# A change to a kernel

A Trainium2 kernel in raw Bass. Each change is traced through the code before it is run; then its result is given, and at the end why.

## The inputs

From the reference program:

~~~python
kernel_name = 'mk_flamingo_gated_d1_seqx_r4_2bcc33'
~~~

The reference program's inputs, by name, type and shape:

~~~text
x: float32 [8, 256, 512]
ctx_2048: float32 [8, 256, 512]
mask_Bx1x2048_fk1: float32 [8, 1, 512]
g_xattn: float32 [1]
g_ffn: float32 [1]
L0_xattn_Wq: float32 [256, 256]
L0_xattn_bq: float32 [256]
L0_xattn_Wk: float32 [256, 256]
L0_xattn_bk: float32 [256]
L0_xattn_Wv: float32 [256, 256]
L0_xattn_bv: float32 [256]
L0_ffn_Wr: float32 [32, 512]
L0_ffn_U: float32 [32, 512, 16]
L0_ffn_V: float32 [32, 16, 512]
L0_ffn_attr: float32 [32, 32]
L0_ffn_Wa: float32 [1, 32]
~~~

## The kernel

This version passes the check below. Parts that the changes do not touch are left out, as marked.

~~~python
import concourse.bass as bass
from concourse import mybir
from contextlib import ExitStack
F32 = mybir.dt.float32
F32R = mybir.dt.float32r
ALU = mybir.AluOpType
ACT = mybir.ActivationFunctionType
AX_X = mybir.AxisListType.X
B, C, T = 8, 256, 512
D = 16
HG = 4
NG = 4
NT = T // 128
NC = C // 128
# ... lines 15 to 36 left out
def build(nc, x, ctx_, mask, mask_cols, mask_quads, g_x, g_f, wqT, wkT, wvT, bq, bk, bv, wu, v2, attr, wa, out):
    with ExitStack() as st_:
# ... lines 39 to 50 left out
        wq_lo, wq_hi = sb("wq_lo", [128, NC, C], F32R), sb("wq_hi", [128, NC, C], F32R)
# ... lines 52 to 75 left out
        xn_hi, xn_lo = sb("xn_hi", [128, NC, T], F32R), sb("xn_lo", [128, NC, T], F32R)
# ... lines 77 to 146 left out
        def parts_of(b, ct, hi, lo, place):
            if isinstance(b, int) and b == 0 and ct == 1:
                return first_second_half[place:place + 2]
# ... lines 150 to 158 left out
        max_banks = st_.enter_context(nc.psum_tensor("max_banks", [128, 3, 512], F32))
        max_bank = [max_banks[:, i] for i in range(3)]
        exp_banks = st_.enter_context(nc.psum_tensor("exp_banks", [128, 2, 512], F32))
        pv_bank = bank("pv_bank")
        pair_banks = st_.enter_context(nc.psum_tensor("pair_banks", [128, 2, 512], F32))
        bankA, bankB = pair_banks[:, 0], pair_banks[:, 1]
# ... lines 165 to 192 left out
        q_proj, k_proj, v_proj = sem("q_proj"), sem("k_proj"), sem("v_proj")
# ... lines 194 to 201 left out
        xn_done, xn_hi_done, ctx_hi_done, h_done = (
            sem(n) for n in ("xn_done", "xn_hi_done", "ctx_hi_done", "h_done"))
        q_biased, k_biased, q_hi_done, k_hi_done = (
            sem(n) for n in ("q_biased", "k_biased", "q_hi_done", "k_hi_done"))
# ... lines 206 to 228 left out
        def wait_apart(eng, place, *waits):
            for s, value in waits:
                wait(eng, s, value)
            eng.memset(carrier[0:1, place:place + 1], 0.0)
# ... lines 233 to 239 left out
        def max_bank_of(g, u):
            return max_bank[MAX_BANKS[g * UNITS + u]]
# ... lines 242 to 473 left out
        def _(pool):
# ... lines 475 to 502 left out
            def low_xn(b, ct):
                pool.wait_ge(xn_hi_done, b * 2 + (ct + 1))
                low_part(pool, xn_lo[:, ct], x_sb[:, ct], xn_hi[:, ct], xn_split)
# ... lines 506 to 594 left out
            def mask_q(b, ct):
                pool.wait_ge(q_biased, b * 2 + (ct + 1))
# ... lines 597 to 739 left out
        def _(act):
# ... lines 741 to 750 left out
            def high_xn(b, ct):
                act.wait_ge(xn_done, b * 2 + (ct + 1))
                wait(act, q_proj, b * 2)
                act.activation(xn_hi[:, ct], x_sb[:, ct], ACT.Copy).then_inc(xn_hi_done, 1)
# ... lines 755 to 762 left out
            def bias_q(b, ct, bank=bankB):
# ... lines 764 to 768 left out
                act.activation(qf[:], bank[:], ACT.Identity, bias=bq_sb[:, ct:ct + 1], scale=0.25)\
                   .then_inc(q_biased, 1)
# ... lines 771 to 819 left out
            high_weights(q_consts, 32, wq_sb, wq_hi[:], wq_hi_done)
            bias_k(0, 0, bankA)
# ... lines 822 to 831 left out
            bias_k(0, 1, bankA)
# ... lines 833 to 841 left out
            act.activation(first_max_T[:], bankA[0:2 * UNITS, 0:128], ACT.Copy).then_inc(first_max_copied, 1)
# ... lines 843 to 848 left out
            def body(b, first, last, inputs_left):
                hW, hX, hY = b * 2 - 2, b * 2 - 1, b * 2
                for n in range(SLOTS):
                    g, s = divmod(n, NT)
                    if n == 2 and first:
                        bias_q(b + 1, 0, bankA)
# ... lines 855 to 860 left out
                    if n == 7 and not last:
                        bias_q(b + 1, 1, bankA)
# ... lines 863 to 875 left out
                    if n == 14 and inputs_left:
                        bias_q(b + 2, 0, bankA)
# ... lines 878 to 925 left out
            act.activation(zT[:], bankA[:], ACT.Copy).then_inc(zT_copied, 1)
            exp_scores(B * 2 - 1)
        @block.vector
        def _(dve):
# ... lines 930 to 998 left out
            def split_hT(h):
                dve.wait_ge(hT_hi_done, h + 1)
                dve.tensor_tensor(hT_lo[:], bankA[:], hT_hi[:].bitcast(F32), ALU.subtract).then_inc(hT_split, 1)
# ... lines 1002 to 1050 left out
            low_part(dve, xn_lo[:, 0], x_sb[:, 0], xn_hi[:, 0], xn_split)
# ... lines 1052 to 1054 left out
            low_part(dve, xn_lo[:, 1], x_sb[:, 1], xn_hi[:, 1], xn_split)
            dve.wait_ge(wq_hi_done, 1)
            low_part(dve, wq_lo[:], wq_sb, wq_hi[:], wq_split)
# ... lines 1058 to 1062 left out
            dve.wait_ge(q_biased, 1)
# ... lines 1064 to 1174 left out
            def last_hT(h):
                dve.wait_ge(h_T, h + 1)
                dve.wait_ge(ffn_in, h)
                dve.tensor_copy(hT_hi[:], bankA[:]).then_inc(hT_hi_done, 1)
                split_hT(h)
            def last_scores(h):
                dve.wait_ge(ffn_in, h + 1)
                dve.wait_ge(z_done, h)
                dve.tensor_copy(hU[:, PAD:PAD + E_], max_bank[0][:, 0:E_]).then_inc(hU_done, 1)
# ... lines 1184 to 1190 left out
            def last_z(h):
# ... lines 1192 to 1194 left out
                for bank, start, s0, s1 in ((max_bank[0], E_, 0, E_FIRST), (max_bank[1], 0, E_FIRST, E_)):
                    count = s1 - s0
                    dve.tensor_tensor(z[:, s0 * R:s1 * R].rearrange("p (s r) -> p s r", r=R),
                                      bank[:, start:start + count * R].rearrange("p (s r) -> p s r", r=R),
                                      gs[:, s0:s1].unsqueeze(2).to_broadcast([128, count, R]), ALU.mult)\
                       .then_inc(z_done, 1)
            def last_zT(h):
                dve.wait_ge(z_T, h + 1)
                dve.wait_ge(ffn_out, h)
                dve.tensor_copy(zT_hi[:], bankA[:]).then_inc(zT_hi_done, 1)
                dve.wait_ge(zT_hi_done, h + 1)
                dve.tensor_tensor(zT_lo[:], bankA[:], zT_hi[:].bitcast(F32), ALU.subtract).then_inc(zT_split, 1)
# ... lines 1207 to 1237 left out
        def _(pe):
            released = {"A": (z_done, 0), "B": (z_done, 0)}
            banks = {"A": bankA, "B": bankB}
# ... lines 1241 to 1269 left out
            def tiles(parts, count, cols=slice(None)):
                return [[t[:, c, cols] for c in range(count)] for t in parts]
            def column_tiles(parts):
                return [[t[:, k * 128:(k + 1) * 128] for k in range(NT)] for t in parts]
            def project_q(b, ct, name="B"):
                pe.wait_ge(xn_split, b * 2 + 2)
                take(name, q_biased, b * 2 + (ct + 1))
                product(banks[name][:], tiles((wq_hi, wq_lo), NC, slice(ct * 128, (ct + 1) * 128)),
                        tiles((xn_hi, xn_lo), NC), q_proj)
            def project_k(b, ct, name="B"):
                pe.wait_ge(ctx_split, b * 2 + 2)
                take(name, k_biased, b * 2 + (ct + 1))
                product((bankA if name == "A" else bankB)[:], tiles((wk_hi, wk_lo), NC, slice(ct * 128, (ct + 1) * 128)),
# ... lines 1283 to 1289 left out
            def project_qk(b, ct, phase):
                if phase == 0:
                    pe.wait_ge(xn_split, b * 2 + 2)
                    pe.wait_ge(ctx_split, b * 2 + 2)
                    take_pair((q_biased, b * 2 + ct + 1), (k_biased, b * 2 + ct + 1))
                cols = slice(ct * 128, (ct + 1) * 128)
                sides = (((wq_hi, wq_lo), (xn_hi, xn_lo)), ((wk_hi, wk_lo), (ctx_hi, ctx_lo)))
                terms = [(lambda i, rows, c=c, a=a: sides[i][0][a][rows, c, cols], lambda i, rows, c=c, r=r: sides[i][1][r][rows, c])
                         for c in range(NC) for a, r in ((0, 0), (0, 1), (1, 0))]
                row_tiles(phase, (bankA, bankB), terms, qk_half, b * 2 + ct - 1, (q_proj, k_proj))
# ... lines 1300 to 1325 left out
                    wait(pe, max_done, (b * NG + g) * UNITS + (v + 1 - max_bank_age(g, v)))
                    rows = slice(e * 64, e * 64 + K_MAX)
                    pe.matmul(max_bank_of(g, v)[:], qa[rows, g, p, tt * 128:(tt + 1) * 128], ka[rows, g, p],
                              start=True, stop=True).then_inc(max_logits, 1)
            def exp_pair(b, g, s, p, last):
                if s == 0 and p == 0:
                    pe.wait_ge(max_loaded[g], b * 32 + (32 if g else 64))
                n = g * NT + s
                pair = ((b * NG + g) * NT + s) * PAIRS + p
                if isinstance(b, int) and b == 0 and n == 0 and p == 0:
                    pe.wait_ge(v_biased_done, 2)
                if two_pairs(n - 1, last):
                    pe.wait_ge(exp_done, pair - 1)
                elif p and two_pairs(n, last):
                    pe.wait_ge(max_done, B * NG * UNITS)
                else:
                    wait(pe, exp_done, pair)
                banks = logit_banks(n, p, last)
                for e in range(2):
                    rows = slice(e * 64, e * 64 + K_EXP)
                    pe.matmul(banks[:, e], ka[rows, g, p, s * 128:(s + 1) * 128], qa[rows, g, p],
                              start=True, stop=True).then_inc(exp_logits, 1)
            def probs_v(b, g, s):
                G = b * NG + g
                pe.wait_ge(exp_done, (G * NT + s + 1) * PAIRS)
                if s == 0:
                    pe.wait_ge(v_ready, G + 1)
                    wait(pe, pv_T, G)
                for j in range(HG):
                    mm = pe.matmul(pv_bank[32 * j:32 * j + 32], v_ext[:, g, s, j], probs[:, s % 2, j],
                                   start=(s == 0), stop=(s == NT - 1), skip_group_check=True)
                mm.then_inc(pv_step, 1)
            def transpose4(dst, tiles, done):
                for k in range(NT):
                    mm = pe.transpose(dst[:, k * 128:(k + 1) * 128], tiles(k), ident[:])
                mm.then_inc(done, 1)
            def turn_rows(src, start, done):
                pe.matmul(pair_banks[:, 0, start:start + 64], wq_hi[0:64, 0, 0:128], wq_hi[0:64, 0, 0:64], start=True, stop=True)
                for k in range(NT):
                    for r in range(2):
                        rows = slice(r * 64, r * 64 + 64)
                        mm = pe.transpose(pair_banks[:, r, start + k * 64:start + (k + 1) * 64],
                                          src[rows, k * 128:(k + 1) * 128], ident[rows, rows])
                mm.then_inc(done, 1)
            def transpose_h(h):
                pe.wait_ge(h_done, h + 1)
                take_pair((hT_copied, h + 1))
                turn_rows(h_sb, 0, h_T)
            def transpose_z(h):
                pe.wait_ge(z_done, h + 1)
                take_pair((zT_copied, h + 1))
                turn_rows(z, HALF, z_T)
            def ffn_first(h, phase):
                if phase == 0:
                    pe.wait_ge(hT_split, h + 1)
                    pe.wait_ge(wu_split, NT)
                    take_pair((hU_done, h + 1))
                terms = [(lambda i, rows, k=k, a=a: a[rows, k * 128:(k + 1) * 128],
                          lambda i, rows, k=k, r=r: r[rows, k, i * FHALF:(i + 1) * FHALF])
                         for k in range(NT) for a, r in ((hT_hi, wu_hi), (hT_hi, wu_lo), (hT_lo, wu_hi))]
                row_tiles(phase, (bankA[:, 0:FHALF], bankB[:, 0:FHALF]), terms, ffn_first_half, h + 1, (ffn_in, None))
            def ffn_second(h, phase):
                if phase == 0:
                    pe.wait_ge(zT_split, h + 1)
                    pe.wait_ge(v2_split, NT)
                    take_pair((y_done, h + 1))
                terms = [(lambda i, rows, k=k, a=a: a[rows, k * 128:(k + 1) * 128],
                          lambda i, rows, k=k, r=r: r[rows, k, i * HALF:(i + 1) * HALF])
                         for k in range(NT) for a, r in ((zT_hi, v2_hi), (zT_hi, v2_lo), (zT_lo, v2_hi))]
                row_tiles(phase, (bankA[:, 0:HALF], bankB[:, 0:HALF]), terms, ffn_second_half, h + 1, (ffn_out, None))
            def low_last_product(dst, lhs, rhs, low_ready, done):
                (lhs_hi, lhs_lo), (rhs_hi, rhs_lo) = lhs, rhs
                count = len(lhs_hi)
                for k in range(count):
                    pe.matmul(dst, lhs_hi[k], rhs_hi[k], start=(k == 0), stop=False)
                    pe.matmul(dst, lhs_hi[k], rhs_lo[k], start=False, stop=False)
                pe.wait_ge(*low_ready)
                for k in range(count):
                    mm = pe.matmul(dst, lhs_lo[k], rhs_hi[k], start=False, stop=(k == count - 1))
                mm.then_inc(done, 1)
# ... lines 1406 to 1414 stand in the diff
                take("B", q_biased, 1)
                for n, (c, w, r) in enumerate(steps):
                    if n == 0:
                        pe.wait_ge(wq_hi_done, 1)
                    if n in (0, 2):
                        pe.wait_ge(xn_split, c + 1)
                    if n == 4:
                        pe.wait_ge(wq_split, 1)
                    mm = pe.matmul(bankB[:], w[:, c, 0:128], r[:, c], start=(n == 0), stop=(n == len(steps) - 1))
                mm.then_inc(q_proj, 1)
            pe.wait_ge(wk_split, 1)
            project_k(0, 0, "A")
            project_first_q()
            project_k(0, 1, "A")
            project_q(0, 1)
            pe.wait_ge(wv_split, 1)
            project_first_v(0)
            project_first_v(1)
            for m in range(PAIR_UNITS):
                max_pair(0, 0, m)
            pe.wait_ge(ident_ready, 7)
            pe.wait_ge(max_parts, 1)
            take("A", first_max_copied, 1)
            pe.transpose(bankA[0:2 * UNITS, 0:128], neg_max_parts[:].bitcast(F32), ident[:]).then_inc(first_max_turned, 1)
            for m in range(EARLY):
                max_pair(0, 1, m)
            pe.wait_ge(padded, 2)
            def body(b, first, last, inputs_left):
                hV, hW, hX, hY = b * 2 - 3, b * 2 - 2, b * 2 - 1, b * 2
                second = isinstance(b, int) and b == 1
                if first:
                    pair_free[:] = [(first_max_copied, 1), (q_biased, 2)]
                elif second:
                    pair_free[:] = [(hT_copied, 1)]
                else:
                    pair_free[:] = [(y_done, hV + 1)]
                for n in range(SLOTS):
                    g, s = divmod(n, NT)
                    maxima(b, n, 0, first, last)
                    exp_pair(b, g, s, 0, last)
                    if two_pairs(n, last):
                        exp_pair(b, g, s, 1, last)
                    if s or g or not first:
                        probs_v(*((b, g) if s else before(b, g)), (s - 1) % NT)
                    if n == 7 and not (first or last):
                        transpose_z(hW)
                    if n == 14 and not (first or last):
                        transpose_z(hX)
                    if not two_pairs(n, last):
                        maxima(b, n, 1, first, last)
                        exp_pair(b, g, s, 1, last)
                        maxima(b, n, 2, first, last)
                    if n in (0, 1) and first:
                        project_qk(b + 1, 0, n)
                    if n == 0 and not (first or second):
                        ffn_second(hV, 1)
                    if n in (1, 2) and not first:
                        ffn_first(hW, n - 1)
                    if n in (3, 4) and not last:
                        project_v(b + 1, n - 3)
                    if n in (5, 6) and not last:
                        project_qk(b + 1, 1, n - 5)
                    if n == 7 and not (first or last):
                        transpose_h(hX)
                    if n == 4 and last:
                        transpose_h(hX)
                    if n == 5 and last:
# ... lines 1482 to 1487 stand in the diff
                        ffn_second(hW, n - 8)
                    if n in (10, 11) and not (first or last):
                        ffn_first(hX, n - 10)
                    if n == 11 and last:
                        transpose_z(hX)
                    if n in (12, 13) and last:
                        ffn_first(hY, n - 12)
                    if n in (12, 13) and inputs_left:
                        project_qk(b + 2, 0, n - 12)
                    if n == 10 and last:
                        transpose_h(hY)
                    if n == 14 and not last:
                        transpose_h(hY)
                    if n in (14, 15) and last:
                        ffn_second(hX, n - 14)
                    if n == 15 and not (first or last):
                        ffn_second(hX, 0)
            batches(pe, body)
            h = B * 2 - 1
            probs_v(B - 1, NG - 1, NT - 1)
# ... lines 1508 to 1520 stand in the diff
            pe.wait_ge(zT_hi_done, h)
            z_hi, z_lo = column_tiles((zT_hi, zT_lo))
            terms = [(z_hi[k], v) for k in range(NT) for v in (v2_hi[:, k], v2_lo[:, k])]
            low_terms = [(z_lo[k], v2_hi[:, k]) for k in range(NT)]
            for n, (a, r) in enumerate(terms[:4]):
                pe.matmul(bankB, a, r, start=(n == 0), stop=False)
            pe.wait_ge(hT_hi_done, h + 1)
            for n in range(2):
                low_last_product(max_bank[n][:, 0:FHALF], column_tiles((hT_hi, hT_lo)),
                             tiles((wu_hi, wu_lo), NT, slice(n * FHALF, (n + 1) * FHALF)), (hT_split, h + 1), ffn_in)
            for a, r in terms[4:]:
                pe.matmul(bankB, a, r, start=False, stop=False)
            pe.wait_ge(zT_split, h)
            for n, (a, r) in enumerate(low_terms):
                mm = pe.matmul(bankB, a, r, start=False, stop=(n == NT - 1))
            mm.then_inc(ffn_out, 1)
            pe.wait_ge(z_done, h + 2)
            pe.wait_ge(hT_split, h + 1)
            transpose4(bankA, lambda k: z[:, k * 128:(k + 1) * 128], z_T)
            pe.wait_ge(zT_hi_done, h + 1)
            pe.wait_ge(exp_done, SLOTS * B * PAIRS)
            for n in range(2):
                low_last_product(exp_banks[:, n, 0:HALF], column_tiles((zT_hi, zT_lo)),
                             tiles((v2_hi, v2_lo), NT, slice(n * HALF, (n + 1) * HALF)), (zT_split, h + 1), ffn_out)
def kernel(**inputs):
    import numpy as np
    import concourse.bacc as bacc
    from concourse.bass_utils import run_bass_kernel_spmd
    a = {k: np.asarray(v) for k, v in inputs.items()}
    def column_tiles(v):
        return v.reshape(-1, 128).T
    def by_channel(v):
        return v.reshape(v.shape[:-1] + (NC, 128 // D, D)).swapaxes(-1, -2).reshape(v.shape)
    named = {
        "x": a["x"].reshape(B * C, T),
        "ctx": a["ctx_2048"].reshape(B * C, T),
        "mask": a["mask_Bx1x2048_fk1"],
        "mask_cols": column_tiles(a["mask_Bx1x2048_fk1"].reshape(-1)),
        "mask_quads": np.tile(a["mask_Bx1x2048_fk1"].reshape(-1, 32).T, (4, 1)),
        "g_x": a["g_xattn"],
        "g_f": a["g_ffn"],
        "wqT": by_channel(a["L0_xattn_Wq"].T),
        "wkT": by_channel(a["L0_xattn_Wk"].T),
        "wvT": a["L0_xattn_Wv"].T,
        "bq": column_tiles(by_channel(a["L0_xattn_bq"])),
        "bk": column_tiles(by_channel(a["L0_xattn_bk"])),
        "bv": a["L0_xattn_bv"],
        "wu": np.concatenate([a["L0_ffn_Wr"].T, a["L0_ffn_U"].transpose(1, 0, 2).reshape(T, E_ * R)], axis=1),
        "v2": a["L0_ffn_V"].reshape(E_ * R, T),
        "attr": a["L0_ffn_attr"],
        "wa": a["L0_ffn_Wa"],
    }
    nc = bacc.Bacc("TRN2", target_bir_lowering=False, num_devices=1)
    arrays, aps = {}, []
    for name, v in named.items():
        v = np.ascontiguousarray(v)
        arrays["in_" + name] = v
        aps.append(nc.dram_tensor("in_" + name, v.shape, mybir.dt.from_np(v.dtype), kind="ExternalInput").ap())
    out = nc.dram_tensor("out_0", (B * C, T), F32, kind="ExternalOutput").ap()
    build(nc, *aps, out)
    r = run_bass_kernel_spmd(nc, [arrays], core_ids=[0])
    return r.results[0]["out_0"].reshape(B, C, T)
~~~

## The check

Each version is built for the chip and then run in the instruction-level simulator with its race detector on. The run must end, and the outputs must be finite and agree with the reference within bounds. A version can fail by a data race, a semaphore race, a deadlock, NaN or inf, wrong values, a read of memory that it has not written, or a refusal by the build. The simulator fills memory that was never written with NaN and refuses most reads of bytes that still belong to an earlier tile.

## Change 1, to the kernel above

~~~diff
--- before.py
+++ after.py
@@ -1406,9 +1406,9 @@
             def maxima(b, n, i, first, last):
                 for mb, mg, m in max_share(b, n, i, first, last):
                     max_pair(mb, mg, m)
-            def keep_running(count):
+            def keep_running(count, place):
                 for n in range(count):
-                    pe.matmul(max_bank[2], wq_hi[:, 0, 0:128], xn_hi[:, 0], start=True, stop=True)
+                    pe.matmul(place, wq_hi[:, 0, 0:128], xn_hi[:, 0], start=True, stop=True)
             def project_first_q():
                 steps = [(c, w, r) for c in range(NC) for w, r in ((wq_hi, xn_hi), (wq_hi, xn_lo))]
                 steps += [(c, wq_lo, xn_hi) for c in range(NC)]
@@ -1482,6 +1482,9 @@
                         transpose_z(hW)
                     if n in (6, 7) and last:
                         ffn_first(hX, n - 6)
+                    if n in (8, 9, 10, 11) and first:
+                        pe.wait_ge(q_biased, 4)
+                        keep_running(4, bankA)
                     if n in (8, 9) and not (first or last):
                         ffn_second(hW, n - 8)
                     if n in (8, 9) and last:
@@ -1508,13 +1511,13 @@
             pe.wait_ge(z_done, h)
             pe.wait_ge(y_done, h - 1)
             transpose4(bankA, lambda k: z[:, k * 128:(k + 1) * 128], z_T)
-            keep_running(3)
+            keep_running(3, max_bank[2])
             pe.wait_ge(pv_summed, B * NG)
-            keep_running(8)
+            keep_running(8, max_bank[2])
             pe.wait_ge(xp_done, h + 1)
-            keep_running(3)
+            keep_running(3, max_bank[2])
             pe.wait_ge(stats2_done, h + 1)
-            keep_running(4)
+            keep_running(4, max_bank[2])
             pe.wait_ge(h_done, h + 1)
             pe.wait_ge(zT_copied, h)
             transpose4(bankA, lambda k: h_sb[:, k * 128:(k + 1) * 128], h_T)
~~~

### Trace

1. The diff, hunk by hunk.
 - Hunk 1: `keep_running(count)` gains a `place` argument. The output was `max_bank[2]` and is now `place`. The operands stay `wq_hi[:, 0, 0:128]` and `xn_hi[:, 0]`.
 - Hunk 2: in the PE `body`, for n = 8, 9, 10, 11 with `first`, there is a new `pe.wait_ge(q_biased, 4)` followed by `keep_running(4, bankA)`. It touches bankA, `q_biased`, `wq_hi` and `xn_hi`.
 - Hunk 3: the four tail calls now pass `max_bank[2]`.

2. Hunks 1 and 3. The tail calls have counts 3, 8, 3, 4 before and after, with the same bank and operands. `place` is always supplied. The tail emits the same instructions as before, so nothing changes there.

3. Hunk 2, legality. `wq_hi[:, 0, 0:128]` is 128 partitions by 128 columns, F32R. `xn_hi[:, 0]` is 128 by T = 512, F32R. The output `bankA = pair_banks[:, 0]` is [128, 512] F32, which is 2048 bytes and exactly one bank. Each matmul has `start=True, stop=True`. The Trainium skill's PSUM page allows one matmul to write at most one bank of 512 fp32 columns, and this fits. The operands are the pair that the tail already multiplies.

4. Is bankA free when the new matmuls write it? The users of bankA in the first body are `project_qk(b + 1, 0, n)` at n = 0, 1, `project_v(b + 1, n - 3)` at n = 3, 4 and `project_qk(b + 1, 1, n - 5)` at n = 5, 6; the two `project_qk` put q in bankA and k in bankB. ACT reads them with `bias_q(b + 1, 0, bankA)` at n = 2 and `bias_q(b + 1, 1, bankA)` at n = 7. Counting `q_biased`: batch 0 gives 1 and 2 (`pair_free` starts from `(q_biased, 2)`), the read at n = 2 gives 3, and the read at n = 7 gives 4. So value 4 means that the last ACT read of bankA has completed. The new writes wait for exactly that.

5. What comes next on bankA? At n = 12, `project_qk(b + 2, 0, 0)` writes it, from the same engine and later in the queue. The skill's TensorE page has MATMULs starting and completing in program order, so the dummy results are overwritten by a group that starts afresh. Nobody reads them: the next printed ACT read of bankA is `bias_q(b + 2, 0, bankA)` at n = 14. The exponent and max work uses other banks. The bank side closes.

6. Can the new wait hang PE at n = 8? ACT's `bias_q(1, 1)` needs `q_proj` at 4, which the n = 6 half of `project_qk(1, 1)` gives. In slot 8 both `exp_pair(b, g, s, 0, last)` and the p = 1 call are issued before the wait, so none of the scores that ACT needs up to its n = 7 iteration stand behind it. No cycle appears in the printed lines. The three later waits on 4 are already met.

7. Now the operands. `wq_hi` is written once, by `high_weights(q_consts, 32, wq_sb, wq_hi[:], wq_hi_done)` before the body, and the batch 0 projections have already read it under a wait. It stays fixed.

8. `xn_hi` is not fixed. One buffer `[128, NC, T]` serves every batch. Its writer for later batches is ACT:
 `act.wait_ge(xn_done, b * 2 + (ct + 1))`, `wait(act, q_proj, b * 2)`, `act.activation(xn_hi[:, ct], x_sb[:, ct], ACT.Copy)`.
 For batch 2, ct 0, the waits are `xn_done >= 5` and `q_proj >= 4`. The second is the only printed guard that says "PE has finished reading xn_hi".

9. When does `q_proj` reach 4? Batch 0 gives two; `project_qk(1, 0)` gives the third; `project_qk(1, 1)` gives the fourth at the end of n = 6. Before this change that was the last PE read of batch 1's `xn_hi`, so the guard was complete. Now PE reads `xn_hi[:, 0]` sixteen more times, four in each of n = 8 to 11. `keep_running` increments no semaphore, so the `q_proj` count does not tell ACT that these reads ended.

10. Must the batch 2 write happen near those reads? At n = 12, `project_qk(b + 2, 0, n - 12)` with b = 0 waits `pe.wait_ge(xn_split, b * 2 + 2)` = 6 for batch 2. `low_xn(2, ct)` on the Pool produces that, and it waits `xn_hi_done >= 5` and 6. So `high_xn(2, 0)` and `high_xn(2, 1)` must complete before PE gets past that wait in slot 12, and after `q_proj` 4 in slot 6. The window for rewriting `xn_hi[:, 0]` contains all the new reads.

11. Could some other chain order them? The exact call slot of `high_xn` on ACT lies among the left-out lines. For example, these two placements would be ordered.
 - Before the n = 7 `bias_q`, where `q_biased` 4 would put the write ahead of the reads. The printed n = 7 line leaves little room, since batch 1's last projection ends only at n = 6.
 - After ACT has waited for slot 12's scores. PE issues `exp_pair` of slot 12 after slot 11's dummies and before the `xn_split` wait, so this would order the write after the reads, but it leaves the whole split chain on PE's critical path.
 
 A placement after ACT's slot 8, 9, 10 or 11 scores, and before the next slot's, leaves that slot's dummies uncovered. Within slot 11, `exp_pair` precedes `keep_running`, so even the slot 11 score increments do not cover that slot's dummies.

12. Does a value error matter? The dummy products are discarded, so wrong bytes do no harm to outputs. The conflict is an ACT write against a PE read of the same SBUF bytes, which the race detector sees regardless of values.

13. Weighing. The bankA writes, the dependency cycle, the shapes and the tail all close. The reuse guard for `xn_hi` counts only `q_proj`, which the new readers do not advance, and the refill for batch 2 has to fall before slot 12's projection. The forecast is a data race on `xn_hi[:, 0]` between ACT's `high_xn(2, 0)` and PE's `keep_running(4, bankA)`. The residual doubt is the unseen slot of that ACT call.

Verdict before the run: it fails with a data race (chance of passing: 10 in 100).

### Result

The version failed with a data race.

~~~text
RaceCondition: Single-core race (core 0)
WRITE(xn_hi) without proper synchronization with prior op READ(xn_hi) which is PE instruction #317, but this WRITE is only synchronized with PE instructions through #313.
Prior Instruction I-4722 :  PE Matmult out=[dt.float32@pair_banks_set:[[1024, 128], [1, 512]]] in=[dt.float32r@xn_hi_set:[[1024, 128], [1, 512]], dt.float32r@wq_hi_set:[[512, 128], [1, 128]]] start_tensor_calc=True stop_tensor_calc=True tile_size=(128, 128) tile_position=(0, 0) 
Current Instruction I-1894 : ACT Activation wait:S[q_proj]>=4 out=[dt.float32r@xn_hi_set:[[1024, 128], [1, 512]]] in=[dt.float32@x_sb_set:[[1024, 128], [1, 512]], 0, 1, 0] func=ActivationFunctionType.Copy  update:S[xn_hi_done]++1
~~~

## Trying a fix

Steps 9 and 10 found it: ACT I-1894 writes `xn_hi` under `q_proj >= 4`, covered only through PE #313, while dummy I-4722, PE #317, reads it. The dummies need an operand with no refill; `wq_hi` is one, and ACT's refill gains no wait.

~~~diff
--- before.py
+++ after.py
@@ -1409,5 +1409,6 @@
             def keep_running(count, place):
                 for n in range(count):
-                    pe.matmul(place, wq_hi[:, 0, 0:128], xn_hi[:, 0], start=True, stop=True)
+                    for c in range(NC):
+                        pe.matmul(place[:, c * C:(c + 1) * C], wq_hi[:, 0, 0:128], wq_hi[:, c], start=True, stop=True)
             def project_first_q():
                 steps = [(c, w, r) for c in range(NC) for w, r in ((wq_hi, xn_hi), (wq_hi, xn_lo))]
~~~

The dummies no longer read `xn_hi`, and `wq_hi` is only read once the bodies run. Two matmuls of 256 columns fill the same 512 columns of the same bank, and `turn_rows` already uses `wq_hi` on both sides. `bankA` stays guarded by `q_biased` at 4 and no semaphore count moves. The tail calls change operand as well, without a new reader of their bank. The remaining risk is a fault on `bankA`, or one in left-out lines, that the first race hid. Chance of passing: 90 in 100.

The patched version passed the check.

The run confirms that the race on `xn_hi` is gone and that the wait on `q_biased` does not hang; it was not run on a chip. The patch cures the fault by removing the conflicting read, with no added order. That nothing rewrites `wq_hi` once the bodies run rests partly on left-out lines; the pass found no conflict there. The patch gives up the single 512-column matmul: each dummy is now two of 256 columns, in the four tail calls too, where `xn_hi` was not at fault. Hunk 3 was not tested alone.

## Why change 1 failed

The deciding rule is the race checker's: a write must be ordered after every prior read of the same bytes. A wait on a count orders only the work finished before the increments that it counts, and the dummies come later and increment nothing.

Before the change, the batch's projections were the last printed reads of the buffer before its refill, so the guard was complete. The tail dummies read it too, likely safe because no batch is left to refill.

On a chip (not run) the access would be truly unordered, but the printed code discards the products: bankA is overwritten before any printed read. Likely only the checker objects.

The trace in hindsight. Steps 8 to 10 decided it. Step 4 is incomplete where it says "The users of bankA in the first body are" the projections at n = 0, 1, 3, 4, 5, 6: `project_qk(b + 2, 0, n - 12)` at n = 12, 13 and `transpose_h(hY)` at n = 14 also write it. They come later on the same queue, so its conclusion stands, and the patched version, which keeps the bankA writes, passed.

Step 11 left the slot of `high_xn` open because those ACT lines are left out. The first result settles that the write is not ordered after all the dummy reads. Step 6 could close the cycle only over printed lines; the pass settles it, since the wait is unchanged. Step 7 rests partly on the left-out body of `high_weights`, and step 9's place for `q_proj` 4 on `row_tiles`, also left out, as does step 5's claim that the next group on bankA starts afresh.

To carry over. When filler matmuls are added in a loop, check every operand they read against its next writer: a guard that counts the projections does not cover reads issued afterwards that increment nothing, even if their results are discarded.
